# Pre-norm multi-head attention with an adjacency mask and a residual add

A Trainium2 kernel in raw Bass, and a series of changes to it. Each change is traced through the code, then its result is given.

Each engine runs its own prologue, `body(0, first=True)`, a loop over the middle batches and `body(B - 1, last=True)`; on every engine but sync a body is 128 slots, one per pair of a four-block row group and a key block. In each slot the tensor engine transposes four blocks of probabilities into `T`, contracts earlier ones into `O`, in even slots scores ahead into `S`, and fits projections, transposed layernorm tiles and output transposes into the single bank `misc`. Scalar makes the float32r high parts and the exponentials, vector makes low parts, masked minima and layernorm statistics, gpsimd makes K and V low parts, normalises and finishes outputs, and sync issues the DMAs. Semaphores with absolute counts computed from batch, pair, slot and chunk order everything; `before` returns the semaphore and count by which the previous holder of `misc` has released it.

## The inputs

The reference program's inputs, by name, type and shape:

~~~text
x: float32 [16, 1024, 512]
adj: float32 [1024, 1024]
L0_gnn_Wq: float32 [512, 512]
L0_gnn_bq: float32 [512]
L0_gnn_Wk: float32 [512, 512]
L0_gnn_bk: float32 [512]
L0_gnn_Wv: float32 [512, 512]
L0_gnn_bv: float32 [512]
~~~

## The kernel

This version passes the check below.

~~~python
from contextlib import ExitStack
import numpy as np
import concourse.bass as bass
from concourse import mybir
F32 = mybir.dt.float32
F32R = mybir.dt.float32r
BF16 = mybir.dt.bfloat16
ALU = mybir.AluOpType
ACT = mybir.ActivationFunctionType
AX = mybir.AxisListType
P = 128
B, N, D, H = 16, 1024, 512, 8
HD = D // H
C = D // P
NB = N // P
PAIRS = H // 2
GROUPS = 2 * H
GB = NB // 2
UNITS = GROUPS * NB
SBLOCKS = H * NB
SCALE = float(HD) ** -0.5
EPS = 1e-5
MASKED = 1.0e9
HALF = N // 2
RING = 8
LEAD = 5
LAG = 2
PT = 3
CHUNKS = ((1, 0), (0, 0), (0, 1), (1, 1))
Q_CHUNKS = [k for k, (w, _) in enumerate(CHUNKS) if w == 0]
K_CHUNKS = [k for k, (w, _) in enumerate(CHUNKS) if w == 1]
QK_SLOTS = ((3, 4), (5, 6), (8, 9), (11, 12))
QK_START = {32 * p + s: (p, k) for p in range(PAIRS) for k, (s, _) in enumerate(QK_SLOTS)}
QK_AT = {32 * p + s: (p, k) for p in range(PAIRS) for k, (_, s) in enumerate(QK_SLOTS)}
HIGH_AFTER = (1, 2)
LOW_AFTER = (1, 3)
HT_SLOTS = (83, 85, 87, 88, 91, 92, 95, 96)
HT_AT = {s: t for t, s in enumerate(HT_SLOTS)}
NORM_AT = {s - 2: t for t, s in enumerate(HT_SLOTS)}
STATS_SLOTS = ((5, 7, 13), (37, 39, 45), (69, 71))
STATS_AT = {s: t for t, s in enumerate(sum(STATS_SLOTS, ()))}
STATS_TILES = [[STATS_AT[s] for s in slots] for slots in STATS_SLOTS]
V_SLOTS = (121, 123, 124, 125, 126, 127)
V_FROM = V_SLOTS[0]
V_EARLY = len(V_SLOTS)
V_AT = {s: (1, j) for j, s in enumerate(V_SLOTS)} | {j: (0, V_EARLY + j) for j in range(NB - V_EARLY)}
V_SPLIT_AT = {s + 1: v for s, v in V_AT.items() if s + 1 < UNITS} | {0: (0, V_EARLY - 1)}
XLN = 2
XLN_USES = [len(range(r, NB, XLN)) for r in range(XLN)]
def some(n):
    return not (isinstance(n, int) and n <= 0)
def adj_preln_kernel(nc, x, adj, Wq, bq, Wk, bk, Wv, bv, out):
    with ExitStack() as ctx:
        def sb(name, shape, dt=F32):
            return ctx.enter_context(nc.sbuf_tensor(name, shape, dt))
        def sem(name):
            return ctx.enter_context(nc.semaphore(name))
        wqk_dram = nc.dram_tensor("wqk_split", [PAIRS, P, 2 * C * 2 * P], F32, kind="Internal").ap()
        probs = sb("probs", [P, RING, N])
        mask = sb("mask", [P, NB, N], BF16)
        hT = sb("hT", [P, 2, C, N], F32R)
        vs = sb("vs", [P, NB, H, 2 * HD], F32R)
        qA = sb("qA", [P, N], F32R)
        kA = sb("kA", [P, 2, N], F32R)
        qB = sb("qB", [P, 2, N], F32R)
        kB = sb("kB", [P, 2, 2, N], F32R)
        wv = sb("wv", [P, 2, C, D], F32R)
        wqk = sb("wqk", [P, 2, C, 2, P], F32R)
        pT = sb("pT", [P, PT, 2, GB * P], F32R)
        oT = sb("oT", [P, GB * P])
        xres = sb("xres", [P, 2, NB, P])
        xln = sb("xln", [P, XLN, D])
        proj = sb("proj", [P, 2, HALF])
        bv_all = sb("bv_all", [P, D])
        bqk = sb("bqk", [P, 2, PAIRS])
        ident = sb("ident", [P, P])
        yparts = sb("yparts", [P, GB, 2, HD])
        negmax = sb("negmax", [P, RING])
        rowsum = sb("rowsum", [P, 2 * RING])
        rinv = sb("rinv", [P, 2, GB])
        bn = sb("bn", [P, XLN, nc.vector.BN_STATS_DIM])
        mv = sb("mv", [P, NB, 2])
        rstd = sb("rstd", [P, NB])
        negmean = sb("negmean", [P, NB])
        minus_half = sb("minus_half", [P, 1])
        stage = probs[:, 0:6, :].rearrange("p a n -> p (a n)").rearrange(
            "p (w c n) -> p w c n", w=3, c=C)
        wqk_stage = vs[:, 2:8, :, :].rearrange("p a h d -> p (a h d)").rearrange(
            "p (r w c l n) -> p r w c l n", r=PAIRS - 1, w=2, c=C, l=2)
        x0 = [probs[:, 6:8, :].rearrange("p a (t n) -> p (a t) n", n=D),
              xres[:, :, :, :].rearrange("p a i c -> p (a i c)").rearrange("p (t n) -> p t n", n=D)]
        S = ctx.enter_context(nc.psum_tensor("S", [P, 2, N], F32))
        T = ctx.enter_context(nc.psum_tensor("T", [P, 2, GB * P], F32))
        O = ctx.enter_context(nc.psum_tensor("O", [P, GB * P], F32))
        misc = ctx.enter_context(nc.psum_tensor("misc", [P, D], F32))
        h_banks = [S[:, i, half * HALF:(half + 1) * HALF] for i in range(2) for half in range(2)]
        mm_banks = [T[:, 0, :], T[:, 1, :], O[:], misc[:]]
        w_in, adj_in = [sem(f"w_in{w}") for w in range(3)], [sem(f"adj_in{i}") for i in range(4)]
        x0_in, b_in = [sem(f"x0_in{i}") for i in range(4)], sem("b_in")
        wv_split, wqk_split = sem("wv_split"), sem("wqk_split")
        wqk_stored = [sem(f"wqk_stored{r}") for r in range(PAIRS)]
        w0_split = sem("w0_split")
        w_hi, wv_hi = sem("w_hi"), sem("wv_hi")
        mask_made, consts, ident_zero = sem("mask_made"), sem("consts"), sem("ident_zero")
        bias_made = sem("bias_made")
        wqk_in = sem("wqk_in")
        xln_in = [sem(f"xln_in{r}") for r in range(XLN)]
        xres_in = [sem(f"xres_in{r}") for r in range(2)]
        stored = [sem(f"stored{r}") for r in range(2)]
        bn_done, mv_done, ln_part, ln_done = sem("bn_done"), sem("mv_done"), sem("ln_part"), sem("ln_done")
        h_turned, h_hi, h_lo = sem("h_turned"), sem("h_hi"), sem("h_lo")
        qk_mm, qk_evac, qk_high = sem("qk_mm"), sem("qk_evac"), sem("qk_high")
        q_low, k_low, k_copied = sem("q_low"), sem("k_low"), sem("k_copied")
        v_mm, v_biased, v_hi, v_ready = sem("v_mm"), sem("v_biased"), sem("v_hi"), sem("v_ready")
        scored, shifted, exped = sem("scored"), sem("shifted"), sem("exped")
        turned, p_hi, p_lo, contracted = sem("turned"), sem("p_hi"), sem("p_lo"), sem("contracted")
        inverted, y_copied = sem("inverted"), sem("y_copied")
        o_copied, o_turned, y_summed, y_scaled, y_added = (
            sem("o_copied"), sem("o_turned"), sem("y_summed"), sem("y_scaled"), sem("y_added"))
        dve_passed, gp_passed, sp_passed = sem("dve_passed"), sem("gp_passed"), sem("sp_passed")
        block = ctx.enter_context(nc.Block())
        def qk_buffers(pair, second):
            if not second:
                return qA[:, :], kA[:, :, :]
            return qB[:, pair % 2, :], kB[:, pair % 2, :, :]
        def x_tile(b, t):
            return xln[:, t % XLN, :] if some(b) else x0[t // GB][:, t % GB, :]
        def before(b, slot, is_y, last):
            uses = []
            for s in range(slot + 1):
                if s in V_AT and not (last and s >= V_FROM):
                    nxt, j = V_AT[s]
                    uses.append((s, False, v_biased, NB * (b + nxt) + j + 1))
                if s in QK_START and not (last and QK_START[s][0] == PAIRS - 1):
                    p, k = QK_START[s]
                    uses.append((s, False, qk_evac, 4 * (PAIRS * b + p + 1) + k + 1))
                if s in HT_AT and not last:
                    uses.append((s, False, h_lo, NB * (b + 1) + HT_AT[s] + 1))
                if s % NB == LAG and some(GROUPS * b + s // NB):
                    uses.append((s, True, y_copied, GROUPS * b + s // NB))
            at = [n for n, use in enumerate(uses) if use[:2] == (slot, is_y)][0]
            if at == 0:
                return v_biased, NB * b + V_EARLY
            return uses[at - 1][2:]
        @block.sync
        def _(sp):
            def load_xln(b, t):
                sp.sem_inc(sp_passed)
                sp.dma_start(xln[:, t % XLN, :], x[b, t * P:(t + 1) * P, :]).then_inc(xln_in[t % XLN], 16)
            def load_xres(b, p):
                sp.sem_inc(sp_passed)
                src = x[b].rearrange("(i t) c -> t i c", t=P)[:, :, p * P:(p + 1) * P]
                sp.dma_start(xres[:, p % 2], src).then_inc(xres_in[p % 2], 16)
            def load_wqk(p):
                sp.dma_start(wqk[:].rearrange("p w c l n -> p (w c l n)").bitcast(F32),
                             wqk_dram[p]).then_inc(wqk_in, 16)
            def copy_k(b, p, half):
                cols = slice(half * HALF, (half + 1) * HALF)
                sp.wait_ge(k_low, 4 * (PAIRS * b + p) + 2 * (half + 1))
                for second in range(2):
                    _, k = qk_buffers(p, second)
                    own, other = (slice(0, HD), slice(HD, P))[::-1 if second else 1]
                    sp.dma_start(k[other, :, cols].bitcast(F32), k[own, :, cols].bitcast(F32)
                                 ).then_inc(k_copied, 16)
            def store(b, p):
                sp.sem_inc(sp_passed)
                dst = out[b].rearrange("(i t) c -> t i c", t=P)[:, :, p * P:(p + 1) * P]
                sp.dma_start(dst, xres[:, p % 2]).then_inc(stored[p % 2], 16)
            for w, src in enumerate((bq, bk)):
                sp.dma_start(bqk[:, w, :], src.rearrange("(r p) -> p r", p=P),
                             allow_slow_non_contiguous=True).then_inc(b_in, 16)
            sp.dma_start(bv_all[:], bv.partition_broadcast(P)).then_inc(b_in, 16)
            for i in range(4):
                src = x[0, 2 * i * P:(2 * i + 2) * P].rearrange("(t p) n -> p t n", p=P)
                sp.dma_start(x0[i // 2][:, 2 * (i % 2):2 * (i % 2) + 2], src).then_inc(x0_in[i], 16)
            for w, src in ((1, Wk), (0, Wq), (2, Wv)):
                sp.dma_start(stage[:, w], src.rearrange("(c p) n -> p c n", p=P)).then_inc(w_in[w], 16)
            adj_blocks = adj.rearrange("(i p) n -> p i n", p=P)
            def load_adj(i):
                sp.dma_start(probs[:, 2 * i:2 * i + 2, :], adj_blocks[:, 2 * i:2 * i + 2]).then_inc(adj_in[i], 16)
            sp.wait_ge(h_turned, GB)
            load_adj(3)
            for w in (1, 0):
                sp.wait_ge(w0_split, 2 - w)
                sp.wait_ge(wqk_split, (PAIRS - 1) * (2 - w))
                load_adj(w)
            sp.wait_ge(wv_split, 1)
            load_adj(2)
            def store_wqk(r):
                src = (wqk[:] if r == 0 else wqk_stage[:, r - 1]).rearrange("p w c l n -> p (w c l n)")
                sp.dma_start(wqk_dram[r], src.bitcast(F32)).then_inc(wqk_stored[r], 16)
            store_wqk(1)
            store_wqk(2)
            for half in range(2):
                copy_k(0, 0, half)
            store_wqk(3)
            store_wqk(0)
            sp.wait_ge(h_turned, NB)
            for t in range(XLN):
                load_xln(1, t)
            for p in range(2):
                load_xres(0, p)
            sp.wait_ge(qk_mm, 4)
            for r in range(PAIRS):
                sp.wait_ge(wqk_stored[r], 16)
            load_wqk(1)
            def body(b, first=False, last=False):
                for p in range(PAIRS):
                    if p < len(STATS_SLOTS) and not last:
                        for t in STATS_TILES[p][:2]:
                            if t < XLN and not first:
                                sp.wait_ge(h_turned, NB * (b + 1))
                            if t >= XLN:
                                sp.wait_ge(bn_done, NB * (b + 1) + t - XLN + 1)
                            if not (first and t < XLN):
                                load_xln(b + 1, t)
                    if not (first and p == 0):
                        sp.wait_ge(y_added, 4 * (PAIRS * b + p))
                        if p == 0:
                            store(b - 1, PAIRS - 1)
                        else:
                            store(b, p - 1)
                        if not (last and p == PAIRS - 1):
                            r = (p + 1) % 2
                            sp.wait_ge(stored[r], 16 * (2 * b + (p + 1) // 2))
                            if p == PAIRS - 1:
                                load_xres(b + 1, 0)
                            else:
                                load_xres(b, p + 1)
                    if not (last and p == PAIRS - 1):
                        copy_k(b, p + 1, 0)
                    if p < len(STATS_SLOTS) and not last:
                        for t in STATS_TILES[p][2:]:
                            sp.wait_ge(bn_done, NB * (b + 1) + t - XLN + 1)
                            load_xln(b + 1, t)
                    if p == len(STATS_SLOTS) - 1 and not last:
                        sp.wait_ge(bn_done, NB * (b + 2))
                        for t in range(XLN):
                            load_xln(b + 1, t)
                    if not (last and p == PAIRS - 1):
                        copy_k(b, p + 1, 1)
                    if not (last and p >= PAIRS - 2):
                        sp.wait_ge(qk_mm, 4 * (PAIRS * b + p + 1) + 4)
                        load_wqk((p + 2) % PAIRS)
                    if p == len(STATS_SLOTS) - 1 and not last:
                        for t in range(XLN, NB):
                            sp.wait_ge(h_turned, NB * (b + 1) + t - XLN + 1)
                            load_xln(b + 1, t)
            body(0, first=True)
            with sp.Fori(1, B - 1) as b:
                body(b)
            body(B - 1, last=True)
            sp.wait_ge(y_added, GROUPS * B)
            store(B - 1, PAIRS - 1)
            for r in range(2):
                sp.wait_ge(stored[r], 16 * B * PAIRS // 2)
        @block.gpsimd
        def _(gp):
            gp.memset(ident[:], 0.0).then_inc(ident_zero, 1)
            gp.memset(minus_half[:], -0.5).then_inc(ident_zero, 1)
            gp.wait_ge(ident_zero, 2)
            gp.affine_select(out=ident[:], in_=ident[:], compare_op=ALU.not_equal, fill=1.0, base=0,
                             pattern=[[-1, P]], channel_multiplier=1).then_inc(consts, 1)
            def spread(b, t, tiles=1):
                n, ts = NB * b + t, slice(t, t + tiles)
                gp.wait_ge(mv_done, n + tiles)
                gp.sem_inc(gp_passed)
                gp.tensor_scalar(rstd[:, ts], mv[:, ts, 1], EPS, None, ALU.add).then_inc(ln_part, tiles)
                gp.tensor_scalar(negmean[:, ts], mv[:, ts, 0], -1.0, None, ALU.mult).then_inc(ln_part, tiles)
                gp.wait_ge(ln_part, 3 * n + 2 * tiles)
                gp.tensor_tensor(rstd[:, ts], rstd[:, ts], minus_half[:].to_broadcast([P, tiles]),
                                 ALU.pow).then_inc(ln_part, tiles)
            def normalise(b, t):
                r = t % XLN
                if some(b):
                    gp.wait_ge(xln_in[r], 16 * (XLN_USES[r] * (2 * b - 1) + t // XLN + 1))
                gp.wait_ge(ln_part, 3 * (NB * b + (t + 1 if some(b) else t // 2 * 2 + 2)))
                gp.sem_inc(gp_passed)
                tile = x_tile(b, t)
                gp.tensor_scalar(tile, tile, negmean[:, t:t + 1], rstd[:, t:t + 1],
                                 ALU.add, ALU.mult).then_inc(ln_done, 1)
            def split_v(b, j):
                gp.wait_ge(v_hi, NB * b + j + 1)
                v3 = vs[:, j, :, :].bitcast(F32)
                gp.tensor_tensor(vs[:, j, :, HD:], proj[:, j % 2, :].rearrange("p (h d) -> p h d", h=H),
                                 v3[:, :, :HD], ALU.subtract).then_inc(v_ready, 1)
            def low_k(b, p, k):
                n, half = 2 * (PAIRS * b + p) + K_CHUNKS.index(k), CHUNKS[k][1]
                cols = slice(half * HALF, (half + 1) * HALF)
                gp.wait_ge(qk_high, 4 * (PAIRS * b + p) * 2 + 2 * k + 2)
                for second in range(2):
                    _, hi_lo = qk_buffers(p, second)
                    rows = slice(HD * second, HD * second + HD)
                    gp.tensor_tensor(hi_lo[rows, 1, cols], proj[rows, k % 2, :],
                                     hi_lo[rows, 0, cols].bitcast(F32), ALU.subtract).then_inc(k_low, 1)
                    gp.wait_ge(k_low, 2 * n + 1 + second)
                gp.sem_inc(gp_passed)
            def finish(b, g):
                n, p = GROUPS * b + g, (g // 4) % 2
                y = yparts[:, :, 0]
                gp.wait_ge(y_copied, n + 1)
                gp.tensor_tensor(y, y, yparts[:, :, 1], ALU.add).then_inc(y_summed, 1)
                gp.wait_ge(inverted, n + 1)
                gp.wait_ge(y_summed, n + 1)
                gp.tensor_tensor(y, y, rinv[:, g % 2, :].unsqueeze(2).to_broadcast([P, GB, HD]),
                                 ALU.mult).then_inc(y_scaled, 1)
                gp.wait_ge(y_scaled, n + 1)
                if g % 4 == 0:
                    gp.wait_ge(xres_in[p], 16 * (2 * b + (g // 8) + 1))
                cols = HD * ((g // 2) % 2)
                dst = xres[:, p, GB * (g % 2):GB * (g % 2) + GB, cols:cols + HD]
                gp.tensor_tensor(dst, dst, y, ALU.add).then_inc(y_added, 1)
            for t in range(0, NB, 2):
                spread(0, t, 2)
                normalise(0, t)
                normalise(0, t + 1)
            for n in range(2 * (PAIRS - 1)):
                w, r = 1 - n // (PAIRS - 1), n % (PAIRS - 1)
                gp.wait_ge(w_hi, 2 + n + 1)
                parts = wqk_stage[:, r, w]
                gp.tensor_tensor(parts[:, :, 1, :], stage[:, w, :, (r + 1) * P:(r + 2) * P],
                                 parts[:, :, 0, :].bitcast(F32), ALU.subtract).then_inc(wqk_split, 1)
            for k in K_CHUNKS:
                low_k(0, 0, k)
            for j in range(V_EARLY - 1):
                split_v(0, j)
            def body(b, first=False, last=False):
                for u in range(UNITS):
                    if u in STATS_AT and not last:
                        spread(b + 1, STATS_AT[u])
                    if u in NORM_AT and not last:
                        normalise(b + 1, NORM_AT[u])
                    if u in V_SPLIT_AT and not (last and u > V_FROM):
                        nxt, j = V_SPLIT_AT[u]
                        split_v(b + nxt, j)
                    v = u - HIGH_AFTER[1]
                    if v in QK_AT and QK_AT[v][1] in K_CHUNKS and not (last and QK_AT[v][0] == PAIRS - 1):
                        low_k(b, QK_AT[v][0] + 1, QK_AT[v][1])
                    if u % NB == LAG and not (first and u == LAG):
                        if u == LAG:
                            finish(b - 1, GROUPS - 1)
                        else:
                            finish(b, u // NB - 1)
            body(0, first=True)
            with gp.Fori(1, B - 1) as b:
                body(b)
            body(B - 1, last=True)
            finish(B - 1, GROUPS - 1)
        @block.tensor
        def _(pe):
            def turn_h(b, t, free=None, bank=misc):
                pe.wait_ge(ln_done, NB * b + t + 1)
                if free:
                    pe.wait_ge(*free)
                for c in range(C):
                    mm = pe.transpose(bank[:, c * P:(c + 1) * P], x_tile(b, t)[:, c * P:(c + 1) * P], ident[:])
                mm.then_inc(h_turned, 1)
            def project_qk(b, p, k, part, free=None, bank=misc[:]):
                w, half = CHUNKS[k]
                pair = PAIRS * b + p
                cols = slice(half * HALF, (half + 1) * HALF)
                if part == 0:
                    pe.wait_ge(h_lo, NB * (b + p // PAIRS) + GB * (half + 1))
                    if some(pair):
                        pe.wait_ge(wqk_in, 16 * pair)
                    else:
                        pe.wait_ge(w0_split, 2 if k else 1)
                    if free:
                        pe.wait_ge(*free)
                parts = [(c, wl, hl) for c in range(C) for wl, hl in ((0, 0), (0, 1), (1, 0))]
                count = len(parts) // 2
                for n in range(part * count, (part + 1) * count):
                    c, wl, hl = parts[n]
                    mm = pe.matmul(bank, wqk[:, w, c, wl, :], hT[:, hl, c, cols],
                                   start=n == 0, stop=n == len(parts) - 1)
                if part == 1:
                    mm.then_inc(qk_mm, 1)
            def project_v(b, j, free, bank=misc[:]):
                pe.wait_ge(h_lo, NB * (b + 1))
                pe.wait_ge(*free)
                if isinstance(b, int) and b == 0:
                    pe.wait_ge(wv_split, 1)
                parts = [(c, wl, hl) for c in range(C) for wl, hl in ((0, 0), (1, 0), (0, 1))]
                for n, (c, wl, hl) in enumerate(parts):
                    mm = pe.matmul(bank, hT[:, hl, c, j * P:(j + 1) * P], wv[:, wl, c, :],
                                   start=n == 0, stop=n == len(parts) - 1)
                mm.then_inc(v_mm, 1)
            def score(b, s):
                n = SBLOCKS * b + s
                q, k = qk_buffers(s // 16, (s // 8) % 2)
                i = s % NB
                pair = PAIRS * b + s // 16
                pe.wait_ge(q_low, 4 * pair + 3 + (s // 8) % 2)
                pe.wait_ge(k_copied, 64 * (pair + 1))
                if some(n - 1):
                    pe.wait_ge(exped, n - 1)
                for half in range(2):
                    cols = slice(half * HALF, (half + 1) * HALF)
                    dst = S[:, s % 2, cols]
                    pe.matmul(dst, q[:, i * P:(i + 1) * P], k[:, 0, cols], start=True, stop=False)
                    mm = pe.matmul(dst, q[:, i * P:(i + 1) * P], k[:, 1, cols], start=False, stop=True)
                mm.then_inc(scored, 1)
            def turn_probs(b, u):
                n, g, j = UNITS * b + u, u // NB, u % NB
                if j == 0:
                    pe.wait_ge(exped, GB * (GROUPS * b + g + 1))
                if some(n - 1):
                    pe.wait_ge(p_lo, n - 1)
                for i in range(GB):
                    mm = pe.transpose(T[:, u % 2, i * P:(i + 1) * P],
                                      probs[:, (GB * g + i) % RING, j * P:(j + 1) * P], ident[:])
                mm.then_inc(turned, 1)
            def contract_hi(b, u):
                n, g, j, head = UNITS * b + u, u // NB, u % NB, u // (2 * NB)
                if g == 0:
                    pe.wait_ge(v_ready, NB * b + j + 1)
                if j == 0 and some(GROUPS * b + g):
                    pe.wait_ge(o_copied, GROUPS * b + g)
                pe.wait_ge(p_hi, n + 1)
                pe.matmul(O[:], vs[:, j, head, :], pT[:, u % PT, 0, :],
                          start=j == 0, stop=j == NB - 1)
            def contract_lo(b, u):
                n, j, head = UNITS * b + u, u % NB, u // (2 * NB)
                pe.wait_ge(p_lo, n + 1)
                pe.matmul(O[:HD, :], vs[:, j, head, :HD], pT[:, u % PT, 1, :],
                          start=False, stop=j == NB - 1,
                          skip_group_check=j == NB - 1).then_inc(contracted, 1)
            def turn_out(b, g, free):
                pe.wait_ge(o_copied, GROUPS * b + g + 1)
                pe.wait_ge(*free)
                for i in range(GB):
                    mm = pe.transpose(misc[:, i * P:(i + 1) * P], oT[:, i * P:(i + 1) * P], ident[:])
                mm.then_inc(o_turned, 1)
            def score_ahead(b, u, last):
                s = u // 2 + LEAD
                if u % 2 == 0 and s < SBLOCKS:
                    score(b, s)
                if u % 2 == 0 and s >= SBLOCKS and not last:
                    score(b + 1, s - SBLOCKS)
            def fill(b, u, last):
                if u in V_AT and not (last and u >= V_FROM):
                    nxt, j = V_AT[u]
                    project_v(b + nxt, j, before(b, u, False, last))
                if u in QK_START and not (last and QK_START[u][0] == PAIRS - 1):
                    p, k = QK_START[u]
                    project_qk(b, p + 1, k, 0, before(b, u, False, last))
                if u in QK_AT and not (last and QK_AT[u][0] == PAIRS - 1):
                    p, k = QK_AT[u]
                    project_qk(b, p + 1, k, 1)
                if u in HT_AT and not last:
                    turn_h(b + 1, HT_AT[u], before(b, u, False, last))
            pe.wait_ge(consts, 1)
            for t in range(NB):
                turn_h(0, t, (h_lo, t - 3) if t > 3 else None, h_banks[t % 4])
            for k in range(4):
                for part in range(2):
                    project_qk(0, 0, k, part, None, mm_banks[k])
            for j in range(V_EARLY):
                project_v(0, j, (v_biased, j - 3) if j > 3 else (qk_evac, j + 1), mm_banks[j % 4])
            for s in range(LEAD):
                score(0, s)
            def body(b, first=False, last=False):
                for u in range(UNITS):
                    if u % NB == LAG:
                        turn_probs(b, u)
                        score_ahead(b, u, last)
                        contract_hi(b, u - LAG)
                        if u == LAG and not first:
                            turn_out(b - 1, GROUPS - 1, before(b, u, True, last))
                        if u > LAG:
                            turn_out(b, u // NB - 1, before(b, u, True, last))
                        contract_lo(b, u - LAG)
                        continue
                    ended = (b, u - LAG) if u >= LAG else (b - 1, UNITS - LAG + u)
                    if u >= LAG or not first:
                        contract_hi(*ended)
                    turn_probs(b, u)
                    if u >= LAG or not first:
                        contract_lo(*ended)
                    score_ahead(b, u, last)
                    fill(b, u, last)
            body(0, first=True)
            with pe.Fori(1, B - 1) as b:
                body(b)
            body(B - 1, last=True)
            for u in range(UNITS - LAG, UNITS):
                contract_hi(B - 1, u)
                contract_lo(B - 1, u)
            turn_out(B - 1, GROUPS - 1, (y_copied, GROUPS * B - 1))
        @block.scalar
        def _(act):
            def copy_out(b, g):
                n = GROUPS * b + g
                act.wait_ge(contracted, NB * (n + 1))
                if some(n):
                    act.wait_ge(o_turned, n)
                act.copy(oT[:], O[:]).then_inc(o_copied, 1)
            def copy_y(b, g):
                n = GROUPS * b + g
                act.wait_ge(o_turned, n + 1)
                if some(n):
                    act.wait_ge(y_added, n)
                act.copy(yparts[:].rearrange("p i l d -> p (i l d)"), misc[:]).then_inc(y_copied, 1)
            def probs_hi(b, u):
                n = UNITS * b + u
                act.wait_ge(turned, n + 1)
                used = n + 1 - (PT if u >= PT - 1 else PT - 1)
                if some(used):
                    act.wait_ge(contracted, used)
                act.copy(pT[:, u % PT, 0, :], T[:, u % 2, :]).then_inc(p_hi, 1)
            def exponential(b, s):
                n = SBLOCKS * b + s
                free = NB * (GROUPS * b + s // GB - 1)
                if some(free):
                    act.wait_ge(turned, free)
                act.wait_ge(shifted, n + 1)
                act.activation(probs[:, s % RING, :], S[:, s % 2, :], ACT.Exp,
                               bias=negmax[:, s % RING:s % RING + 1], scale=-1.0,
                               accum_out=rowsum[:, s % (2 * RING):s % (2 * RING) + 1]).then_inc(exped, 1)
            def evacuate_qk(b, p, k, bank=misc[:]):
                w, pair = CHUNKS[k][0], PAIRS * b + p
                act.wait_ge(qk_mm, 4 * pair + k + 1)
                if p == 1 and k < 2:
                    act.wait_ge(v_ready, NB * (b + 1) - 1 + k)
                if k >= 2:
                    act.wait_ge(k_low if k - 2 in K_CHUNKS else q_low, 4 * pair + 2)
                elif some(pair):
                    act.wait_ge(k_low if k + 2 in K_CHUNKS else q_low, 4 * pair)
                act.activation(proj[:, k % 2], bank, ACT.Identity, bias=bqk[:, w, p % PAIRS:p % PAIRS + 1],
                               scale=-SCALE if w == 0 else 1.0).then_inc(qk_evac, 1)
            def high(b, p, k, second):
                w, half = CHUNKS[k]
                cols = slice(half * HALF, (half + 1) * HALF)
                q, hi_lo = qk_buffers(p, second)
                rows = slice(HD * second, HD * second + HD)
                if not second:
                    act.wait_ge(qk_evac, 4 * (PAIRS * b + p) + k + 1)
                act.copy(q[rows, cols] if w == 0 else hi_lo[rows, 0, cols],
                         proj[rows, k % 2, :]).then_inc(qk_high, 1)
            def h_high(b, t, bank=misc[:]):
                act.wait_ge(h_turned, NB * b + t + 1)
                act.activation(hT[:, 0, :, t * P:(t + 1) * P], bank.rearrange("p (c n) -> p c n", c=C),
                               ACT.Relu).then_inc(h_hi, 1)
            def v_high(b, j):
                act.wait_ge(v_biased, NB * b + j + 1)
                used = UNITS * (b - 1) + UNITS - NB + j + 1
                if some(used):
                    act.wait_ge(contracted, used)
                elif j > 1:
                    act.wait_ge(wqk_stored[j // 2], 16)
                act.copy(vs[:, j, :, :HD], proj[:, j % 2, :].rearrange("p (h d) -> p h d", h=H)).then_inc(v_hi, 1)
            def w_high(w, r):
                if r == 0:
                    act.wait_ge(w_in[w], 16)
                parts = wqk[:, w] if r == 0 else wqk_stage[:, r - 1, w]
                act.copy(parts[:, :, 0, :], stage[:, w, :, r * P:(r + 1) * P]).then_inc(w_hi, 1)
            for t in range(GB):
                h_high(0, t, h_banks[t % 4])
            for w in (1, 0):
                w_high(w, 0)
            for t in range(GB, NB):
                h_high(0, t, h_banks[t % 4])
            for w in (1, 0):
                for r in range(1, PAIRS):
                    w_high(w, r)
            act.wait_ge(w_in[2], 16)
            act.copy(wv[:, 0], stage[:, 2]).then_inc(wv_hi, 1)
            act.wait_ge(bias_made, 1)
            for k in range(4):
                evacuate_qk(0, 0, k, mm_banks[k])
                high(0, 0, k, 0)
                high(0, 0, k, 1)
            for j in range(V_EARLY - 1):
                v_high(0, j)
            for s in range(LEAD - 1):
                exponential(0, s)
            def body(b, first=False, last=False):
                for u in range(UNITS):
                    if u == 1 and not first:
                        copy_out(b - 1, GROUPS - 1)
                    if u > 1 and u % NB == 1:
                        copy_out(b, u // NB - 1)
                    probs_hi(b, u)
                    s = u // 2 + LEAD - 1
                    if u % 2 == 0 and s < SBLOCKS:
                        exponential(b, s)
                    if u % 2 == 0 and s >= SBLOCKS and not last:
                        exponential(b + 1, s - SBLOCKS)
                    if u == LAG and not first:
                        copy_y(b - 1, GROUPS - 1)
                    if u > LAG and u % NB == LAG:
                        copy_y(b, u // NB - 1)
                    if u in V_SPLIT_AT and not (last and u > V_FROM):
                        nxt, j = V_SPLIT_AT[u]
                        v_high(b + nxt, j)
                    if u in QK_AT and not (last and QK_AT[u][0] == PAIRS - 1):
                        evacuate_qk(b, QK_AT[u][0] + 1, QK_AT[u][1])
                    for second in range(2):
                        v = u - HIGH_AFTER[second]
                        if v in QK_AT and not (last and QK_AT[v][0] == PAIRS - 1):
                            high(b, QK_AT[v][0] + 1, QK_AT[v][1], second)
                    if u in HT_AT and not last:
                        h_high(b + 1, HT_AT[u])
            body(0, first=True)
            with act.Fori(1, B - 1) as b:
                body(b)
            body(B - 1, last=True)
            copy_out(B - 1, GROUPS - 1)
            copy_y(B - 1, GROUPS - 1)
        @block.vector
        def _(dve):
            def stats(b, t):
                r, n = t % XLN, NB * b + t
                if some(b):
                    dve.wait_ge(xln_in[r], 16 * (XLN_USES[r] * 2 * (b - 1) + t // XLN + 1))
                else:
                    dve.wait_ge(x0_in[t // 2], 16)
                dve.bn_stats(bn[:, r, :], x_tile(b, t)).then_inc(bn_done, 1)
                dve.wait_ge(bn_done, n + 1)
                dve.sem_inc(dve_passed)
                dve.bn_aggr(mv[:, t, :], bn[:, r, :]).then_inc(mv_done, 1)
            def h_low(b, t, bank=misc[:]):
                dve.wait_ge(h_hi, NB * b + t + 1)
                cols = slice(t * P, (t + 1) * P)
                dve.scalar_tensor_tensor(hT[:, 1, :, cols], bank.rearrange("p (c n) -> p c n", c=C), 0.0,
                                         hT[:, 0, :, cols].bitcast(F32), ALU.max, ALU.subtract).then_inc(h_lo, 1)
            def low_q(b, p, k, second):
                n, half = 4 * (PAIRS * b + p) + k, CHUNKS[k][1]
                cols = slice(half * HALF, (half + 1) * HALF)
                q, _ = qk_buffers(p, second)
                at = HD * second
                dve.wait_ge(qk_high, 2 * n + 1 + second)
                dve.tensor_tensor(q[HD - at:2 * HD - at, cols], proj[at:at + HD, k % 2, :],
                                  q[at:at + HD, cols].bitcast(F32), ALU.subtract).then_inc(q_low, 1)
            def bias_v(b, j, bank=misc[:]):
                n = NB * b + j
                dve.wait_ge(v_mm, n + 1)
                if j < 2:
                    dve.wait_ge(k_low if j + 2 in K_CHUNKS else q_low, 4 * (PAIRS * b + 1))
                else:
                    dve.wait_ge(v_ready, n - 1)
                dve.tensor_tensor(proj[:, j % 2, :], bank, bv_all[:], ALU.add).then_inc(v_biased, 1)
            def shift(b, s):
                n = SBLOCKS * b + s
                dve.wait_ge(scored, n + 1)
                dve.sem_inc(dve_passed)
                dve.tensor_tensor_reduce(S[:, s % 2, :], S[:, s % 2, :], mask[:, s % NB, :], 1.0,
                                         3.0e38, ALU.add, ALU.min,
                                         negmax[:, s % RING:s % RING + 1]).then_inc(shifted, 1)
            def probs_low(b, u):
                dve.wait_ge(p_hi, UNITS * b + u + 1)
                dve.tensor_tensor(pT[:, u % PT, 1, :], T[:, u % 2, :], pT[:, u % PT, 0, :].bitcast(F32),
                                  ALU.subtract).then_inc(p_lo, 1)
            def invert(b, g):
                n, r = GROUPS * b + g, g % 2
                if some(n - 1):
                    dve.wait_ge(y_added, n - 1)
                dve.wait_ge(exped, GB * (n + 1))
                at = GB * g % (2 * RING)
                dve.reciprocal(rinv[:, r, :], rowsum[:, at:at + GB]).then_inc(inverted, 1)
            dve.wait_ge(b_in, 48)
            dve.tensor_scalar(bqk[:, 0, :], bqk[:, 0, :], -SCALE, None, ALU.mult).then_inc(bias_made, 1)
            for t in range(NB):
                stats(0, t)
            def w_low(n, w):
                dve.wait_ge(w_hi, n)
                dve.tensor_tensor(wqk[:, w, :, 1, :], stage[:, w, :, 0:P], wqk[:, w, :, 0, :].bitcast(F32),
                                  ALU.subtract).then_inc(w0_split, 1)
            for t in range(GB):
                h_low(0, t, h_banks[t % 4])
            w_low(1, 1)
            w_low(2, 0)
            for t in range(GB, NB):
                h_low(0, t, h_banks[t % 4])
            dve.wait_ge(wv_hi, 1)
            dve.tensor_tensor(wv[:, 1], stage[:, 2], wv[:, 0].bitcast(F32), ALU.subtract).then_inc(wv_split, 1)
            for k in Q_CHUNKS:
                low_q(0, 0, k, 0)
                low_q(0, 0, k, 1)
            def make_mask(i):
                dve.wait_ge(adj_in[i], 16)
                dve.tensor_scalar(mask[:, 2 * i:2 * i + 2, :], probs[:, 2 * i:2 * i + 2, :], 0.0, MASKED,
                                  ALU.is_equal, ALU.mult).then_inc(mask_made, 1)
            masks = [3, 1, 0, 2]
            for j in range(V_EARLY):
                bias_v(0, j, mm_banks[j % 4])
                if j in (1, 2, 3, 4):
                    make_mask(masks[j - 1])
            dve.wait_ge(mask_made, 4)
            for s in range(LEAD):
                shift(0, s)
            def body(b, first=False, last=False):
                for u in range(UNITS):
                    if u == LAG and not first:
                        invert(b - 1, GROUPS - 1)
                    if u > LAG and u % NB == LAG:
                        invert(b, u // NB - 1)
                    if u - 1 in HT_AT and not last:
                        h_low(b + 1, HT_AT[u - 1])
                    probs_low(b, u)
                    s = u // 2 + LEAD
                    if u % 2 == 0 and s < SBLOCKS:
                        shift(b, s)
                    if u % 2 == 0 and s >= SBLOCKS and not last:
                        shift(b + 1, s - SBLOCKS)
                    if u in V_AT and not (last and u >= V_FROM):
                        bias_v(b + V_AT[u][0], V_AT[u][1])
                    for second in range(2):
                        v = u - LOW_AFTER[second]
                        if v in QK_AT and QK_AT[v][1] in Q_CHUNKS and not (last and QK_AT[v][0] == PAIRS - 1):
                            low_q(b, QK_AT[v][0] + 1, QK_AT[v][1], second)
                    if u in STATS_AT and not last:
                        stats(b + 1, STATS_AT[u])
            body(0, first=True)
            with dve.Fori(1, B - 1) as b:
                body(b)
            body(B - 1, last=True)
            invert(B - 1, GROUPS - 1)
_INS = ["x", "adj", "L0_gnn_Wq", "L0_gnn_bq", "L0_gnn_Wk", "L0_gnn_bk", "L0_gnn_Wv", "L0_gnn_bv"]
def kernel(**inputs):
    import concourse.bacc as bacc
    from concourse.bass_utils import run_bass_kernel_spmd
    nc = bacc.Bacc("TRN2", target_bir_lowering=False, num_devices=1)
    arrays, args = {}, []
    for name in _INS:
        a = np.ascontiguousarray(inputs[name])
        arrays[f"in_{name}"] = a
        args.append(nc.dram_tensor(f"in_{name}", a.shape, mybir.dt.from_np(a.dtype), kind="ExternalInput").ap())
    args.append(nc.dram_tensor("out_0", (B, N, D), F32, kind="ExternalOutput").ap())
    adj_preln_kernel(nc, *args)
    r = run_bass_kernel_spmd(nc, [arrays], core_ids=[0])
    return r.results[0]["out_0"]
~~~

## The check

Each version is built for the chip and then run in the instruction-level simulator with its race detector on. The run must end, and the outputs must be finite and agree with the reference within bounds. A version can fail by a data race (a PSUM bank conflict among them), a semaphore race, a deadlock, NaN or inf, wrong values, a read of memory that it has not written, or a refusal by the build. The simulator fills memory that was never written with NaN and refuses most reads of bytes that still belong to an earlier tile.

## Change 1, to the kernel above

~~~diff
--- before.py
+++ after.py
@@ -34,12 +34,12 @@
 QK_AT = {32 * p + s: (p, k) for p in range(PAIRS) for k, (_, s) in enumerate(QK_SLOTS)}
 HIGH_AFTER = (1, 2)
 LOW_AFTER = (1, 3)
-HT_SLOTS = (83, 85, 87, 88, 91, 92, 95, 96)
+HT_SLOTS = (71, 77, 80, 83, 87, 91, 94, 97)
 HT_AT = {s: t for t, s in enumerate(HT_SLOTS)}
 NORM_AT = {s - 2: t for t, s in enumerate(HT_SLOTS)}
-STATS_SLOTS = ((5, 7, 13), (37, 39, 45), (69, 71))
-STATS_AT = {s: t for t, s in enumerate(sum(STATS_SLOTS, ()))}
-STATS_TILES = [[STATS_AT[s] for s in slots] for slots in STATS_SLOTS]
+STATS_SLOTS = (5, 7, 11, 13, 37, 39, 43, 45)
+STATS_AT = {s: t for t, s in enumerate(STATS_SLOTS)}
+STORE_AT, COPY_K_AT, WQK_AT = 4, (8, 15), 16
 V_SLOTS = (121, 123, 124, 125, 126, 127)
 V_FROM = V_SLOTS[0]
 V_EARLY = len(V_SLOTS)
@@ -205,16 +205,13 @@
                 sp.wait_ge(wqk_stored[r], 16)
             load_wqk(1)
             def body(b, first=False, last=False):
-                for p in range(PAIRS):
-                    if p < len(STATS_SLOTS) and not last:
-                        for t in STATS_TILES[p][:2]:
-                            if t < XLN and not first:
-                                sp.wait_ge(h_turned, NB * (b + 1))
-                            if t >= XLN:
-                                sp.wait_ge(bn_done, NB * (b + 1) + t - XLN + 1)
-                            if not (first and t < XLN):
-                                load_xln(b + 1, t)
-                    if not (first and p == 0):
+                for u in range(UNITS):
+                    p, v = u // 32, u % 32
+                    if u == 0 and not first and not last:
+                        sp.wait_ge(h_turned, NB * (b + 1))
+                        for t in range(XLN):
+                            load_xln(b + 1, t)
+                    if v == STORE_AT and not (first and p == 0):
                         sp.wait_ge(y_added, 4 * (PAIRS * b + p))
                         if p == 0:
                             store(b - 1, PAIRS - 1)
@@ -227,28 +224,24 @@
                                 load_xres(b + 1, 0)
                             else:
                                 load_xres(b, p + 1)
-                    if not (last and p == PAIRS - 1):
-                        copy_k(b, p + 1, 0)
-                    if p < len(STATS_SLOTS) and not last:
-                        for t in STATS_TILES[p][2:]:
-                            sp.wait_ge(bn_done, NB * (b + 1) + t - XLN + 1)
-                            load_xln(b + 1, t)
-                    if p == len(STATS_SLOTS) - 1 and not last:
-                        sp.wait_ge(bn_done, NB * (b + 2))
-                        for t in range(XLN):
-                            load_xln(b + 1, t)
-                    if not (last and p == PAIRS - 1):
-                        copy_k(b, p + 1, 1)
-                    if not (last and p >= PAIRS - 2):
+                    if u in STATS_AT and not last:
+                        t = STATS_AT[u]
+                        sp.wait_ge(bn_done, NB * (b + 1) + t + 1)
+                        load_xln(b + 1, (t + XLN) % NB)
+                    for half in range(2):
+                        if v == COPY_K_AT[half] and not (last and p == PAIRS - 1):
+                            copy_k(b, p + 1, half)
+                    if u in HT_AT and HT_AT[u] + XLN < NB and not last:
+                        t = HT_AT[u]
+                        sp.wait_ge(h_turned, NB * (b + 1) + t + 1)
+                        load_xln(b + 1, t + XLN)
+                    if v == WQK_AT and not (last and p >= PAIRS - 2):
                         sp.wait_ge(qk_mm, 4 * (PAIRS * b + p + 1) + 4)
                         load_wqk((p + 2) % PAIRS)
-                    if p == len(STATS_SLOTS) - 1 and not last:
-                        for t in range(XLN, NB):
-                            sp.wait_ge(h_turned, NB * (b + 1) + t - XLN + 1)
-                            load_xln(b + 1, t)
             body(0, first=True)
-            with sp.Fori(1, B - 1) as b:
-                body(b)
+            with sp.Fori(0, B // 2 - 1) as two:
+                body(2 * two + 1)
+                body(2 * two + 2)
             body(B - 1, last=True)
             sp.wait_ge(y_added, GROUPS * B)
             store(B - 1, PAIRS - 1)
@@ -342,8 +335,9 @@
                         else:
                             finish(b, u // NB - 1)
             body(0, first=True)
-            with gp.Fori(1, B - 1) as b:
-                body(b)
+            with gp.Fori(0, B // 2 - 1) as two:
+                body(2 * two + 1)
+                body(2 * two + 2)
             body(B - 1, last=True)
             finish(B - 1, GROUPS - 1)
         @block.tensor
@@ -480,8 +474,9 @@
                     score_ahead(b, u, last)
                     fill(b, u, last)
             body(0, first=True)
-            with pe.Fori(1, B - 1) as b:
-                body(b)
+            with pe.Fori(0, B // 2 - 1) as two:
+                body(2 * two + 1)
+                body(2 * two + 2)
             body(B - 1, last=True)
             for u in range(UNITS - LAG, UNITS):
                 contract_hi(B - 1, u)
@@ -712,8 +707,9 @@
                     if u in STATS_AT and not last:
                         stats(b + 1, STATS_AT[u])
             body(0, first=True)
-            with dve.Fori(1, B - 1) as b:
-                body(b)
+            with dve.Fori(0, B // 2 - 1) as two:
+                body(2 * two + 1)
+                body(2 * two + 2)
             body(B - 1, last=True)
             invert(B - 1, GROUPS - 1)
 _INS = ["x", "adj", "L0_gnn_Wq", "L0_gnn_bq", "L0_gnn_Wk", "L0_gnn_bk", "L0_gnn_Wv", "L0_gnn_bv"]
~~~

The change moves `HT_SLOTS` and `STATS_SLOTS`, rewrites the sync engine's body slot by slot, and runs two batches per loop pass on every engine but scalar. Two things are to be checked: whether `project_qk` has finished with the `hT` columns that `h_high` overwrites from slot 71, and whether each sync wait on `bn_done`, `h_turned` or `k_low` can be met without a load queued behind it.

For pair 3 of batch b, `project_qk` uses slots 67–68, 69–70, 72–73 and 75–76, and `CHUNKS` gives the first two half 0. `h_high(b + 1, 0)` in slot 71 writes `hT` columns 0 to 127. It waits for `h_turned`; that `turn_h` waits, through `before`, for the `qk_evac` of chunk 1, which follows its `qk_mm`. Both half-0 chunks have therefore been read. Chunks 2 and 3 read columns 512 to 1023, end in slot 76, and tile 4 first rewrites those columns in slot 87. Neither slot 71 nor slot 77 splits a chunk in `misc`.

Sync loads two tiles in slot 0 (for batch 0, in the prologue), eight on `bn_done` and six on `h_turned`: two passes of eight, as the `xln_in` counts assume. Tile t + 2 is loaded once tile t is released, so `stats` and `normalise` only need loads already issued.

`copy_k` in slot 72 needs gpsimd slot 70, behind `normalise(b + 1, 0)`, whose load stands at slot 43. In slot 79 it needs gpsimd slot 78, behind `normalise(b + 1, 2)`, whose load stands at slot 71. No wait depends on a load behind it.

Verdict: it passes the check.

Result: the version passed the check.

## Change 2, to the kernel above

~~~diff
--- before.py
+++ after.py
@@ -29,7 +29,7 @@
 CHUNKS = ((1, 0), (0, 0), (0, 1), (1, 1))
 Q_CHUNKS = [k for k, (w, _) in enumerate(CHUNKS) if w == 0]
 K_CHUNKS = [k for k, (w, _) in enumerate(CHUNKS) if w == 1]
-QK_SLOTS = ((3, 4), (5, 6), (8, 9), (11, 12))
+QK_SLOTS = ((4, 5), (7, 8), (9, 11), (12, 13))
 QK_START = {32 * p + s: (p, k) for p in range(PAIRS) for k, (s, _) in enumerate(QK_SLOTS)}
 QK_AT = {32 * p + s: (p, k) for p in range(PAIRS) for k, (_, s) in enumerate(QK_SLOTS)}
 HIGH_AFTER = (1, 2)
@@ -480,8 +480,9 @@
                     score_ahead(b, u, last)
                     fill(b, u, last)
             body(0, first=True)
-            with pe.Fori(1, B - 1) as b:
-                body(b)
+            with pe.Fori(0, B // 2 - 1) as two:
+                body(2 * two + 1)
+                body(2 * two + 2)
             body(B - 1, last=True)
             for u in range(UNITS - LAG, UNITS):
                 contract_hi(B - 1, u)
~~~

The change shifts `QK_SLOTS`, with the third chunk now started in slot 9 and ended in slot 11, and runs two batches per loop pass on the tensor engine. Two things are to be checked: whether the two tensor `body` calls cover batches 1 to `B - 2` once each in order, and whether every `project_qk` chunk owns `misc` from its start to its `qk_evac`, `turn_out` included.

`pe.Fori(0, B // 2 - 1)` gives `two` the values 0 to 6, so `body(2 * two + 1)` and `body(2 * two + 2)` take batches 1 to 14 in order, between `body(0, first=True)` and `body(B - 1, last=True)`. The loop holds.

For pair 1 the chunks own `misc` in slots 4–5, 7–8, 9–11 and 12–13. The branch `u % NB == LAG` puts a `turn_out` in slots 10, 18 and 26, and slot 10 lies inside chunk 2. In `body(0, first=True)`, `turn_out(0, 0)` takes its wait from `before`: the use ahead is chunk 2, released at `qk_evac` 4 * 1 + 2 + 1 = 7. The prologue gave 4 and chunks 0 and 1 made it 6.

The seventh increment is `evacuate_qk` of chunk 2 in scalar slot 11. It needs `qk_mm` at 7, which the tensor engine adds in its own slot 11, behind the waiting `turn_out`. Scalar does not even reach slot 11: `copy_y(0, 0)` in slot 10 waits for `o_turned` at 1, which that same `turn_out` adds. The circle closes in batch 0, ahead of the loop, and the kernel deadlocks.

Verdict: it deadlocks.

Result: the version deadlocked.

~~~text
DeadlockException: Deadlock detected!
simulate(): machine quiescent with 46 timeline(s) still parked — deadlock:
  core 0 I-104: parked on SemWait { wait: SyncWait { sync_type: semaphore, id: 143, ant_name: Some("k_low"), wait_mode: sem_ge_imm, wait_value: Some(8), wait_reg: None }, receive_overhead_ns: 0 }
  core 0 I-11311: parked on SemWait { wait: SyncWait { sync_type: semaphore, id: 159, ant_name: Some("o_turned"), wait_mode: sem_ge_imm, wait_value: Some(1), wait_reg: None }, receive_overhead_ns: 8 }
  core 0 I-11312: parked on DeviceAcquire { device: Engine { engine: Activation, component: WAIT_STAGE }, role: OTHER, parts: DeviceParts { mask: 65535, mode: 0 } }
  core 0 I-11314: parked on DeviceAcquire { device: Engine { engine: Activation, component: WAIT_STAGE }, role: OTHER, parts: DeviceParts { mask: 65535, mode: 0 } }
[cut]
~~~

## Change 3, to the kernel above

~~~diff
--- before.py
+++ after.py
@@ -29,7 +29,7 @@
 CHUNKS = ((1, 0), (0, 0), (0, 1), (1, 1))
 Q_CHUNKS = [k for k, (w, _) in enumerate(CHUNKS) if w == 0]
 K_CHUNKS = [k for k, (w, _) in enumerate(CHUNKS) if w == 1]
-QK_SLOTS = ((3, 4), (5, 6), (8, 9), (11, 12))
+QK_SLOTS = ((3, 4), (6, 7), (8, 9), (11, 12))
 QK_START = {32 * p + s: (p, k) for p in range(PAIRS) for k, (s, _) in enumerate(QK_SLOTS)}
 QK_AT = {32 * p + s: (p, k) for p in range(PAIRS) for k, (_, s) in enumerate(QK_SLOTS)}
 HIGH_AFTER = (1, 2)
~~~

The change moves the second projection chunk of each pair one slot later, from slots 5 and 6 to slots 6 and 7. Two things are to be checked: whether `misc` is free under `before` when each moved chunk starts, and whether the `q_low` count that `evacuate_qk` awaits for chunk 3 implies that both `low_q` calls of chunk 1 have read `proj[:, 1]`.

Pair 1 now starts its chunks in slots 3, 6, 8 and 11, and `turn_out` stands in slots 2 and 10. For slot 6 `before` returns the `qk_evac` of chunk 0, added in scalar slot 4; for slot 8 it returns that of chunk 1, added in scalar slot 7. No `turn_out` falls inside 6–7 or 8–9, so `misc` is free each time.

`low_q` runs `LOW_AFTER = (1, 3)` slots after a chunk ends. Chunk 1 ends in slot 7, so its two calls fall in slots 8 and 10; chunk 2 ends in slot 9, so its calls fall in slots 10 and 12. In slot 10 the loop `for second in range(2)` issues chunk 2 with `second` 0 first, then chunk 1 with `second` 1.

The prologue leaves `q_low` at 4. Chunk 1's first call makes 5, chunk 2's first makes 6, chunk 1's second makes 7. `evacuate_qk` for chunk 3 waits for `4 * pair + 2` = 6 and then writes `proj[:, 1]`, while `low_q(0, 1, 1, 1)` may still be reading rows 64 to 127 of it. The `shifted` wait ahead of it on scalar reaches only the `shift` in vector slot 10, which precedes both calls. The write races with that read.

Verdict: it fails with a data race.

Result: the version failed with a data race.

~~~text
RaceCondition: Single-core race (core 0)
WRITE(proj) without proper synchronization with prior op READ(proj) which is DVE instruction #85, but this WRITE is only synchronized with DVE instructions through #84.
Prior Instruction I-11658 : DVE TensorTensor wait:S[qk_high]>=12 out=[dt.float32r@qB_set+1024:[[2048, 64], [1, 512]]] in=[dt.float32@proj_set+66048:[[1024, 64], [1, 512]], dt.float32@qB_set+132096:[[2048, 64], [1, 512]]] op=AluOpType.subtract  update:S[q_low]++1
Current Instruction I-8646 : ACT Activation wait:S[q_low]>=6 out=[dt.float32@proj_set+512:[[1024, 128], [1, 512]]] in=[dt.float32@misc_set:[[512, 128], [1, 512]], dt.float32@bqk_set+5:[[8, 128], [1, 1]], 1, 0] func=ActivationFunctionType.Identity  update:S[qk_evac]++1
~~~

## Change 4, on top of change 1

~~~diff
--- before.py
+++ after.py
@@ -278,8 +278,8 @@
                 gp.tensor_tensor(vs[:, j, :, HD:], proj[:, j % 2, :].rearrange("p (h d) -> p h d", h=H),
                                  v3[:, :, :HD], ALU.subtract).then_inc(v_ready, 1)
             def low_k(b, p, k):
-                n, half = 2 * (PAIRS * b + p) + K_CHUNKS.index(k), CHUNKS[k][1]
-                cols = slice(half * HALF, (half + 1) * HALF)
+                n = 2 * (PAIRS * b + p) + k // 2
+                cols = slice(k // 2 * HALF, (k // 2 + 1) * HALF)
                 gp.wait_ge(qk_high, 4 * (PAIRS * b + p) * 2 + 2 * k + 2)
                 for second in range(2):
                     _, hi_lo = qk_buffers(p, second)
@@ -313,7 +313,7 @@
                 parts = wqk_stage[:, r, w]
                 gp.tensor_tensor(parts[:, :, 1, :], stage[:, w, :, (r + 1) * P:(r + 2) * P],
                                  parts[:, :, 0, :].bitcast(F32), ALU.subtract).then_inc(wqk_split, 1)
-            for k in K_CHUNKS:
+            for k in (0, 2):
                 low_k(0, 0, k)
             for j in range(V_EARLY - 1):
                 split_v(0, j)
@@ -597,8 +597,9 @@
                     if u in HT_AT and not last:
                         h_high(b + 1, HT_AT[u])
             body(0, first=True)
-            with act.Fori(1, B - 1) as b:
-                body(b)
+            with act.Fori(0, B // 2 - 1) as two:
+                body(2 * two + 1)
+                body(2 * two + 2)
             body(B - 1, last=True)
             copy_out(B - 1, GROUPS - 1)
             copy_y(B - 1, GROUPS - 1)
~~~

The change computes `low_k`'s count and columns from `k // 2`, makes its prologue loop run over `(0, 2)`, and runs two batches per loop pass on the scalar engine. Two things are to be checked: whether the scalar loop visits batches 1 to `B - 2` once each in order, and whether each prologue `low_k` reads a `proj` half and `kA` high part holding the same K chunk.

`act.Fori(0, B // 2 - 1)` runs `two` from 0 to 6, and the two calls take batches 1 to 14 once each in order. The loop holds.

`CHUNKS` still reads K half 0, Q half 0, Q half 1, K half 1. In the body `low_k` is called for `K_CHUNKS`, 0 and 3, where `k // 2` gives 0 and 1, the former values. The prologue now calls `low_k(0, 0, 2)`, and chunk 2 is Q. That call waits for `qk_high` at 2 * 2 + 2 = 6, reads `proj[0:64, 0]`, which holds Q half 1, and reads `kA[0:64, 0, 512:1024]`.

Those `kA` columns are written by `high(0, 0, 3, 0)`, which makes the seventh `qk_high`, so the wait for 6 does not cover it. In the other direction, the last `k_low` count that scalar waits for before that write is 2, in chunk 2, both parts of `low_k(0, 0, 0)`; in chunk 3 it waits for `qk_mm` at 4, `q_low` at 2 and `qk_evac` at 4, none of which gpsimd adds. Gpsimd's read and scalar's write of `kA` are unordered: a data race. K half 1 of pair 0 also never gets its low part, but values are compared only once the run has ended.

Verdict: it fails with a data race.

Result: the version failed with a data race.

~~~text
RaceCondition: Single-core race (core 0)
WRITE(kA) without proper synchronization with prior op READ(kA) which is Pool instruction #37, but this WRITE is only synchronized with Pool instructions through #36.
Prior Instruction I-763 :  PL TensorTensor wait:S[qk_high]>=6 out=[dt.float32r@kA_set+1536:[[2048, 64], [1, 512]]] in=[dt.float32@proj_set:[[1024, 64], [1, 512]], dt.float32@kA_set+512:[[2048, 64], [1, 512]]] op=AluOpType.subtract  update:S[k_low]++1
Current Instruction I-11923 : ACT TensorCopy wait:S[qk_evac]>=4 out=[dt.float32r@kA_set+512:[[2048, 64], [1, 512]]] in=[dt.float32@proj_set+512:[[1024, 64], [1, 512]]]  update:S[qk_high]++1
~~~

## Change 5, to the kernel above

~~~diff
--- before.py
+++ after.py
@@ -29,7 +29,7 @@
 CHUNKS = ((1, 0), (0, 0), (0, 1), (1, 1))
 Q_CHUNKS = [k for k, (w, _) in enumerate(CHUNKS) if w == 0]
 K_CHUNKS = [k for k, (w, _) in enumerate(CHUNKS) if w == 1]
-QK_SLOTS = ((3, 4), (5, 6), (8, 9), (11, 12))
+QK_SLOTS = ((4, 5), (7, 8), (9, 11), (12, 13))
 QK_START = {32 * p + s: (p, k) for p in range(PAIRS) for k, (s, _) in enumerate(QK_SLOTS)}
 QK_AT = {32 * p + s: (p, k) for p in range(PAIRS) for k, (_, s) in enumerate(QK_SLOTS)}
 HIGH_AFTER = (1, 2)
~~~

The change gives the four projection chunks of each pair new start and end slots, the third now starting in slot 9 and ending in slot 11. Two things are to be checked: whether no `turn_out` falls between the two parts of a chunk accumulating in `misc`, and whether `q_low` and `k_low` still count in the order that `evacuate_qk` assumes before it rewrites `proj`.

`turn_out` stands in the slots with `u % NB == LAG`, which are 2, 10, 18 and 26 of each pair, except slot 2 of batch 0. Chunk 2 of pair 1 adds its first six matmuls in slot 9 and its last six in slot 11, so slot 10 lies between. In `body(0, first=True)` tensor slot 10 calls `turn_out(0, 0)` with `before(b, u, True, last)`, whose preceding use is chunk 2: `qk_evac` at 4 + 2 + 1 = 7. Four evacuations in the prologue and two in slots 5 and 8 make 6.

Number 7 is `evacuate_qk(0, 1, 2)` in scalar slot 11. It waits for `qk_mm` at 7, carried by the last matmul of part 1, which the tensor engine has queued behind `turn_out`. Scalar is also held one slot earlier, where `copy_y(0, 0)` wants `o_turned` at 1 from that `turn_out`. Vector then lacks `p_hi` for slot 11, and sync lacks the `k_low` of chunk 3.

At the second place, `low_q` falls in slots 9, 11, 12 and 14, chunk 1 twice and then chunk 2 twice, and `low_k` in slots 7 and 15. Those counts keep their order, but tensor slot 10 never ends: deadlock.

Verdict: it deadlocks.

Result: the version deadlocked.

~~~text
DeadlockException: Deadlock detected!
simulate(): machine quiescent with 46 timeline(s) still parked — deadlock:
  core 0 I-104: parked on SemWait { wait: SyncWait { sync_type: semaphore, id: 143, ant_name: Some("k_low"), wait_mode: sem_ge_imm, wait_value: Some(8), wait_reg: None }, receive_overhead_ns: 0 }
  core 0 I-11656: parked on SemWait { wait: SyncWait { sync_type: semaphore, id: 153, ant_name: Some("p_hi"), wait_mode: sem_ge_imm, wait_value: Some(12), wait_reg: None }, receive_overhead_ns: 7 }
  core 0 I-11658: parked on DeviceAcquire { device: Engine { engine: DVE, component: WAIT_STAGE }, role: OTHER, parts: DeviceParts { mask: 65535, mode: 0 } }
  core 0 I-11660: parked on DeviceAcquire { device: Engine { engine: DVE, component: WAIT_STAGE }, role: OTHER, parts: DeviceParts { mask: 65535, mode: 0 } }
[cut]
~~~

## Change 6, to the kernel above

~~~diff
--- before.py
+++ after.py
@@ -26,18 +26,15 @@
 LEAD = 5
 LAG = 2
 PT = 3
-CHUNKS = ((1, 0), (0, 0), (0, 1), (1, 1))
-Q_CHUNKS = [k for k, (w, _) in enumerate(CHUNKS) if w == 0]
-K_CHUNKS = [k for k, (w, _) in enumerate(CHUNKS) if w == 1]
-QK_SLOTS = ((3, 4), (5, 6), (8, 9), (11, 12))
+QK_SLOTS = ((4, 6), (8, 9), (12, 14), (16, 17))
 QK_START = {32 * p + s: (p, k) for p in range(PAIRS) for k, (s, _) in enumerate(QK_SLOTS)}
 QK_AT = {32 * p + s: (p, k) for p in range(PAIRS) for k, (_, s) in enumerate(QK_SLOTS)}
 HIGH_AFTER = (1, 2)
-LOW_AFTER = (1, 3)
+LOW_AFTER = (2, 4)
 HT_SLOTS = (83, 85, 87, 88, 91, 92, 95, 96)
 HT_AT = {s: t for t, s in enumerate(HT_SLOTS)}
 NORM_AT = {s - 2: t for t, s in enumerate(HT_SLOTS)}
-STATS_SLOTS = ((5, 7, 13), (37, 39, 45), (69, 71))
+STATS_SLOTS = ((5, 7, 15), (37, 39, 47), (69, 71))
 STATS_AT = {s: t for t, s in enumerate(sum(STATS_SLOTS, ()))}
 STATS_TILES = [[STATS_AT[s] for s in slots] for slots in STATS_SLOTS]
 V_SLOTS = (121, 123, 124, 125, 126, 127)
@@ -285,8 +282,8 @@
                 gp.tensor_tensor(vs[:, j, :, HD:], proj[:, j % 2, :].rearrange("p (h d) -> p h d", h=H),
                                  v3[:, :, :HD], ALU.subtract).then_inc(v_ready, 1)
             def low_k(b, p, k):
-                n, half = 2 * (PAIRS * b + p) + K_CHUNKS.index(k), CHUNKS[k][1]
-                cols = slice(half * HALF, (half + 1) * HALF)
+                n = 2 * (PAIRS * b + p) + k // 2
+                cols = slice(k // 2 * HALF, (k // 2 + 1) * HALF)
                 gp.wait_ge(qk_high, 4 * (PAIRS * b + p) * 2 + 2 * k + 2)
                 for second in range(2):
                     _, hi_lo = qk_buffers(p, second)
@@ -320,7 +317,7 @@
                 parts = wqk_stage[:, r, w]
                 gp.tensor_tensor(parts[:, :, 1, :], stage[:, w, :, (r + 1) * P:(r + 2) * P],
                                  parts[:, :, 0, :].bitcast(F32), ALU.subtract).then_inc(wqk_split, 1)
-            for k in K_CHUNKS:
+            for k in (0, 2):
                 low_k(0, 0, k)
             for j in range(V_EARLY - 1):
                 split_v(0, j)
@@ -334,7 +331,7 @@
                         nxt, j = V_SPLIT_AT[u]
                         split_v(b + nxt, j)
                     v = u - HIGH_AFTER[1]
-                    if v in QK_AT and QK_AT[v][1] in K_CHUNKS and not (last and QK_AT[v][0] == PAIRS - 1):
+                    if v in QK_AT and QK_AT[v][1] % 2 == 0 and not (last and QK_AT[v][0] == PAIRS - 1):
                         low_k(b, QK_AT[v][0] + 1, QK_AT[v][1])
                     if u % NB == LAG and not (first and u == LAG):
                         if u == LAG:
@@ -356,7 +353,7 @@
                     mm = pe.transpose(bank[:, c * P:(c + 1) * P], x_tile(b, t)[:, c * P:(c + 1) * P], ident[:])
                 mm.then_inc(h_turned, 1)
             def project_qk(b, p, k, part, free=None, bank=misc[:]):
-                w, half = CHUNKS[k]
+                w, half = 1 - k % 2, k // 2
                 pair = PAIRS * b + p
                 cols = slice(half * HALF, (half + 1) * HALF)
                 if part == 0:
@@ -518,24 +515,21 @@
                                bias=negmax[:, s % RING:s % RING + 1], scale=-1.0,
                                accum_out=rowsum[:, s % (2 * RING):s % (2 * RING) + 1]).then_inc(exped, 1)
             def evacuate_qk(b, p, k, bank=misc[:]):
-                w, pair = CHUNKS[k][0], PAIRS * b + p
+                w, pair = 1 - k % 2, PAIRS * b + p
                 act.wait_ge(qk_mm, 4 * pair + k + 1)
                 if p == 1 and k < 2:
                     act.wait_ge(v_ready, NB * (b + 1) - 1 + k)
-                if k >= 2:
-                    act.wait_ge(k_low if k - 2 in K_CHUNKS else q_low, 4 * pair + 2)
-                elif some(pair):
-                    act.wait_ge(k_low if k + 2 in K_CHUNKS else q_low, 4 * pair)
+                if some(2 * pair + k // 2):
+                    act.wait_ge(q_low if k % 2 else k_low, 2 * (2 * pair + k // 2))
                 act.activation(proj[:, k % 2], bank, ACT.Identity, bias=bqk[:, w, p % PAIRS:p % PAIRS + 1],
                                scale=-SCALE if w == 0 else 1.0).then_inc(qk_evac, 1)
             def high(b, p, k, second):
-                w, half = CHUNKS[k]
-                cols = slice(half * HALF, (half + 1) * HALF)
+                cols = slice(k // 2 * HALF, (k // 2 + 1) * HALF)
                 q, hi_lo = qk_buffers(p, second)
                 rows = slice(HD * second, HD * second + HD)
                 if not second:
                     act.wait_ge(qk_evac, 4 * (PAIRS * b + p) + k + 1)
-                act.copy(q[rows, cols] if w == 0 else hi_lo[rows, 0, cols],
+                act.copy(q[rows, cols] if k % 2 else hi_lo[rows, 0, cols],
                          proj[rows, k % 2, :]).then_inc(qk_high, 1)
             def h_high(b, t, bank=misc[:]):
                 act.wait_ge(h_turned, NB * b + t + 1)
@@ -625,8 +619,8 @@
                 dve.scalar_tensor_tensor(hT[:, 1, :, cols], bank.rearrange("p (c n) -> p c n", c=C), 0.0,
                                          hT[:, 0, :, cols].bitcast(F32), ALU.max, ALU.subtract).then_inc(h_lo, 1)
             def low_q(b, p, k, second):
-                n, half = 4 * (PAIRS * b + p) + k, CHUNKS[k][1]
-                cols = slice(half * HALF, (half + 1) * HALF)
+                n = 4 * (PAIRS * b + p) + k
+                cols = slice(k // 2 * HALF, (k // 2 + 1) * HALF)
                 q, _ = qk_buffers(p, second)
                 at = HD * second
                 dve.wait_ge(qk_high, 2 * n + 1 + second)
@@ -636,7 +630,7 @@
                 n = NB * b + j
                 dve.wait_ge(v_mm, n + 1)
                 if j < 2:
-                    dve.wait_ge(k_low if j + 2 in K_CHUNKS else q_low, 4 * (PAIRS * b + 1))
+                    dve.wait_ge((k_low, q_low)[j], 4 * (PAIRS * b + 1))
                 else:
                     dve.wait_ge(v_ready, n - 1)
                 dve.tensor_tensor(proj[:, j % 2, :], bank, bv_all[:], ALU.add).then_inc(v_biased, 1)
@@ -674,7 +668,7 @@
                 h_low(0, t, h_banks[t % 4])
             dve.wait_ge(wv_hi, 1)
             dve.tensor_tensor(wv[:, 1], stage[:, 2], wv[:, 0].bitcast(F32), ALU.subtract).then_inc(wv_split, 1)
-            for k in Q_CHUNKS:
+            for k in (1, 3):
                 low_q(0, 0, k, 0)
                 low_q(0, 0, k, 1)
             def make_mask(i):
@@ -707,7 +701,7 @@
                         bias_v(b + V_AT[u][0], V_AT[u][1])
                     for second in range(2):
                         v = u - LOW_AFTER[second]
-                        if v in QK_AT and QK_AT[v][1] in Q_CHUNKS and not (last and QK_AT[v][0] == PAIRS - 1):
+                        if v in QK_AT and QK_AT[v][1] % 2 and not (last and QK_AT[v][0] == PAIRS - 1):
                             low_q(b, QK_AT[v][0] + 1, QK_AT[v][1], second)
                     if u in STATS_AT and not last:
                         stats(b + 1, STATS_AT[u])
~~~

The change alternates K and Q chunks by the parity of `k`, replacing the `CHUNKS` tables, spreads `QK_SLOTS` further apart, and moves `LOW_AFTER` and two `STATS_SLOTS` entries later. Two things are to be checked: whether the waits in `evacuate_qk` and `bias_v` cover the last reader of each `proj` half, and whether each chunk holds `misc` undisturbed and finishes before the next pair's `score` needs it.

Even chunks are now K and use `proj[:, 0]`; odd ones are Q and use `proj[:, 1]`. Each K chunk adds 2 to `k_low`, each Q chunk 2 to `q_low`. `evacuate_qk` waits for `2 * (2 * pair + k // 2)` of the matching one, which is every earlier chunk of its half. `low_q` falls in slots 11, 13, 19 and 21, chunk 1 wholly before chunk 3, so the count names the right readers. `bias_v` waits for `k_low` at j = 0 and `q_low` at j = 1, both `4 * (PAIRS * b + 1)`, all chunks through pair 0 of that batch. The `v_ready` wait at `p == 1` covers `split_v` of tiles 6 and 7.

Chunks hold `misc` in slots 4–6, 8–9, 12–14 and 16–17 of each pair; `turn_out` falls in 2, 10, 18 and 26. Pair 3 ends in slot 81, before `HT_SLOTS` begins at 83, so `hT` is intact too. From slot 8 to slot 18 each `before` wait is met by scalar in an earlier slot: 6, 9, 10, 14, 17.

`score` for the next pair starts in slot 22. Its `q_low` count `4 * pair + 3` is reached in vector slot 19, and the second `copy_k` waits for the `k_low` of gpsimd slot 16.

Verdict: it passes the check.

Result: the version passed the check.
